# A change to a kernel

A Trainium2 kernel in raw Bass for eight cores. Each change is traced through the code before it is run; then its result is given, and at the end why.

## The inputs

From the reference program:

~~~python
kernel_name = 'mk_sandwich_d1_jaxref_1024_231fb4'
def setup_inputs(seed: int = 0):
    np.random.seed(seed)
    _w = jnp.asarray
    def _L0_attn_setup():
        import jax, jax.numpy as jnp
        import numpy as np
        import math
        N_HEAD = 16
        N_KV_HEAD = 4
        WINDOW = 512
        EPS = 1e-06
        def _rotate_half(t):
            t1, t2 = jnp.split(t, 2, axis=-1)
            return jnp.concatenate([-t2, t1], axis=-1)
        def _rope_tables(T, head_dim):
            theta = 1.0 / 10000.0 ** (jnp.arange(0, head_dim, 2, dtype=jnp.float32) / head_dim)
            pos = jnp.arange(T, dtype=jnp.float32)
            freqs = jnp.outer(pos, theta)
            cos = jnp.concatenate([jnp.cos(freqs), jnp.cos(freqs)], axis=-1)
            sin = jnp.concatenate([jnp.sin(freqs), jnp.sin(freqs)], axis=-1)
            return (cos, sin)
        key = jax.random.key(seed)
        k1, k2, k3, k4 = jax.random.split(key, 4)
        B, T, C = (1, 2048, 1024)
        kv_out = 2 * N_KV_HEAD * (C // N_HEAD)
        x = jax.random.normal(k1, (B, T, C), dtype=jnp.float32)
        Wq = jax.random.normal(k2, (C, C), dtype=jnp.float32) * 0.02
        Wkv = jax.random.normal(k3, (kv_out, C), dtype=jnp.float32) * 0.02
        Wproj = jax.random.normal(k4, (C, C), dtype=jnp.float32) * 0.02
        return {'x': x, 'Wq': Wq, 'Wkv': Wkv, 'Wproj': Wproj}
    _L0_attn_in = _L0_attn_setup()
    def _L0_ffn_setup():
        import jax, jax.numpy as jnp
        import numpy as np
        B, S, D = (4, 2048, 1024)
        N_EXPERTS, EXPERT_SIZE = (16, 256)
        WIDTH = N_EXPERTS * EXPERT_SIZE
        key = jax.random.key(seed)
        k_x, k_w1, k_w2, k_g = jax.random.split(key, 4)
        x = jax.random.normal(k_x, (B, S, D), dtype=jnp.float32)
        w1 = jax.random.normal(k_w1, (D, WIDTH), dtype=jnp.float32) / np.sqrt(D).astype(np.float32)
        b1 = jnp.zeros((WIDTH,), dtype=jnp.float32)
        w2 = jax.random.normal(k_w2, (WIDTH, D), dtype=jnp.float32) / np.sqrt(WIDTH).astype(np.float32)
        b2 = jnp.zeros((D,), dtype=jnp.float32)
        return {'x': x, 'w1': w1, 'b1': b1, 'w2': w2, 'b2': b2}
    _L0_ffn_in = _L0_ffn_setup()
    _d = {
        "L0_attn_x": _L0_attn_in["x"],
        "L0_attn_Wq": _L0_attn_in["Wq"],
        "L0_attn_Wkv": _L0_attn_in["Wkv"],
        "L0_attn_Wproj": _L0_attn_in["Wproj"],
        "L0_ffn_w1": _L0_ffn_in["w1"],
        "L0_ffn_b1": _L0_ffn_in["b1"],
        "L0_ffn_w2": _L0_ffn_in["w2"],
        "L0_ffn_b2": _L0_ffn_in["b2"],
    }
    _x0 = _d["L0_attn_x"]
    _d["L0_attn_x"] = jax.random.normal(jax.random.fold_in(jax.random.key(seed), 1), (16, 2048, 1024), dtype=_x0.dtype)
    del _x0
    return _d
~~~

## The kernel

This version passes the check below.

~~~python
import contextlib
import numpy as np
import ml_dtypes
import concourse.bass as bass
import concourse.mybir as mybir
from concourse.bass_utils import run_bass_kernel_spmd
F32 = mybir.dt.float32
BF16 = mybir.dt.bfloat16
AF = mybir.ActivationFunctionType
OP = mybir.AluOpType
AX = mybir.AxisListType
NCORES = 8
SEQS = 2
T = 2048
D = 1024
NT = T // 128
H = 16
KVH = 4
HD = 64
WIN = 512
DFF = 4096
MFF = DFF // 128
LNEPS = 1e-5
QKEPS = 1e-6
PERM = [0, 4, 1, 5, 2, 6, 3, 7, 8, 12, 9, 13, 10, 14, 11, 15]
NTILES = SEQS * NT
NSUPER = NTILES // 4
QK = D + 256
BT = 2
NBLK = NTILES // BT
BW = 128 * BT
MPG = 512 // BW
GROUPS = MFF // MPG
POSITIONS = 10
F_POS = (0, 1, 3, 4, 6, 7, 8, 9)
F_LAG = 4
F_START = F_LAG
W2_SLOT = 10
NF = NTILES * 8
F_KEPT = NF - 32
ORDER = list(range(NTILES - 4, NTILES)) + list(range(NTILES - 4))
def chunks_of(i):
    t = i % NT
    n = min(t, 4) + 1
    back = [0] + ([n - 1] if n > 1 else []) + list(range(1, n - 1))
    return [i - b for b in back]
def steps_of(i):
    return 2 * len(chunks_of(i)) if i < NTILES else 0
STEP0 = [sum(steps_of(j) for j in range(i)) for i in range(NTILES + 1)]
def step_at(i, p):
    n = len(chunks_of(i)) if i < NTILES else 0
    return p // 5 * n + p % 5 if p % 5 < n else None
def is_masked(i, s):
    c = s % len(chunks_of(i))
    return c == 0 or (c == 1 and i % NT >= 4)
def half_end(k):
    i = k // 2
    return STEP0[i] + (steps_of(i) // 2) * (k % 2 + 1)
TILE_OF = [i for i in range(NTILES) for _ in range(steps_of(i))]
FIRST = [s % len(chunks_of(i)) == 0 for i in range(NTILES) for s in range(steps_of(i))]
VALUES_AT = [POSITIONS * i + p + (2 if p % 5 == 0 else 1)
             for i in range(NTILES) for p in range(POSITIONS) if step_at(i, p) is not None]
ENDED_AT = {VALUES_AT[half_end(k) - 1] + 1: k for k in range(2 * NTILES)}
MASKS = [0]
for _i in range(NTILES):
    for _s in range(steps_of(_i)):
        MASKS.append(MASKS[-1] + int(is_masked(_i, _s)))
SEMS = (
    "d_c", "d_m", "d_cs", "d_wkv", "d_wq0", "d_wq1", "d_wp", "d_w1", "d_w2", "d_w2b", "d_b2",
    "d_xa0", "d_xa1", "d_xr0", "d_xr1", "d_xr2", "d_x1w0", "d_x1w1", "d_x1w2", "d_h0", "d_h1",
    "d_hb0", "d_hb1", "d_x10", "d_x11", "d_x12", "d_o0", "d_o1",
    "p_t1", "p_kv", "p_q", "p_t2", "p_s", "p_av", "p_pj", "p_t3", "p_f", "p_ff",
    "a_sq", "a_qn", "a_exp", "a_r", "a_f", "a_ln1", "a_ln2", "a_ln3", "a_ln4",
    "v_const", "v_ln1", "v_ln2", "v_ln3", "v_ln4", "v_t1", "v_ss", "v_qkn", "v_rope", "v_t2",
    "v_mask", "v_y", "v_pj", "v_t3", "v_z", "v_out",
    "g_ln1", "g_x1", "g_ln3",
)
def build_nc():
    nc = bass.Bass("TRN2", target_bir_lowering=False)
    x_d = nc.dram_tensor("x", [NTILES, 128, D], F32, kind="ExternalInput").ap()
    wq_d = nc.dram_tensor("wq", [128, 8192], F32, kind="ExternalInput").ap()
    wkv_d = nc.dram_tensor("wkv", [128, 4096], F32, kind="ExternalInput").ap()
    wp_d = nc.dram_tensor("wp", [128, 8192], F32, kind="ExternalInput").ap()
    w1_d = nc.dram_tensor("w1", [128, 32768], F32, kind="ExternalInput").ap()
    w2_d = nc.dram_tensor("w2", [128, 32768], F32, kind="ExternalInput").ap()
    b1_d = nc.dram_tensor("b1f", [128, MFF], F32, kind="ExternalInput").ap()
    b2_d = nc.dram_tensor("b2bc", [128, D], F32, kind="ExternalInput").ap()
    cos_d = nc.dram_tensor("cost", [128, NT * HD], F32, kind="ExternalInput").ap()
    sin_d = nc.dram_tensor("sint", [128, NT * HD], F32, kind="ExternalInput").ap()
    ident_d = nc.dram_tensor("ident", [128, 128], BF16, kind="ExternalInput").ap()
    masks_d = nc.dram_tensor("masks", [128, 256], BF16, kind="ExternalInput").ap()
    x1_d = nc.dram_tensor("x1s", [NTILES, 128, D], F32, kind="Internal").ap()
    w2b_d = nc.dram_tensor("w2b", [128, 32768], BF16, kind="Internal").ap()
    h_d = nc.dram_tensor("hs", [NBLK, 128, MFF * BW], BF16, kind="Internal").ap()
    y_d = nc.dram_tensor("y", [NTILES, 128, D], F32, kind="ExternalOutput").ap()
    with contextlib.ExitStack() as ctx:
        first = contextlib.ExitStack()
        def sb(name, shape, dt, stack=ctx):
            return stack.enter_context(nc.sbuf_tensor("sb_" + name, shape, dt))
        def ps(name, shape):
            return ctx.enter_context(nc.psum_tensor(name, shape, F32))
        w1 = sb("w1", [128, 32768], BF16)
        hst = [sb(f"hst{p}", [128, 2048], BF16) for p in range(2)]
        ln3T = [sb(f"ln3T{p}", [128, 8 * BW], BF16) for p in range(2)]
        xr = [sb(f"xr{p}", [128, D], F32) for p in range(3)]
        ln3 = sb("ln3", [128, D], BF16)
        b1f = sb("b1f", [128, MFF], F32)
        st = sb("st", [128, 160], F32)
        ident = sb("ident", [128, 128], BF16)
        epsc = sb("epsc", [128, 1], F32)
        wkv = sb("wkv", [128, 4096], BF16, first)
        wq = sb("wq", [128, 8192], BF16, first)
        cost = sb("cost", [128, NT * HD], BF16, first)
        sint = sb("sint", [128, NT * HD], BF16, first)
        sq = sb("sq", [128, QK], BF16, first)
        qn = sb("qn", [128, QK], BF16, first)
        qs = sb("qs", [128, QK], BF16, first)
        qr = sb("qr", [128, QK], BF16, first)
        xa = [sb(f"xa{p}", [128, D], F32, first) for p in range(2)]
        ln1 = sb("ln1", [128, D], BF16, first)
        lnT = [sb(f"lnT{p}", [128, D], BF16, first) for p in range(2)]
        wp = sb("wp", [128, 8192], BF16, first)
        qT = [sb(f"qT{p}", [128, D], BF16, first) for p in range(2)]
        KT = sb("KT", [128, 6 * 256], BF16, first)
        VR = sb("VR", [128, 6 * 512], BF16, first)
        E = [sb(f"E{p}", [128, 1024], BF16, first) for p in range(4)]
        rs = [sb(f"rs{p}", [128, 512], F32, first) for p in range(2)]
        yT = [sb(f"yT{p}", [128, D], BF16, first) for p in range(2)]
        masks = sb("masks", [128, 256], BF16, first)
        first.close()
        hb0 = sb("hb0", [128, MFF * 512], BF16)
        w2 = sb("w2", [128, 32768], BF16)
        hb = [hb0[:, :], w1[:, 0:16384]]
        after = w1[:, 16384:32768].bitcast(F32)
        x1r = [after[:, p * D:(p + 1) * D] for p in range(3)]
        z = [after[:, (3 + p) * D:(4 + p) * D] for p in range(2)]
        b2r = after[:, 5 * D:6 * D]
        SS = ps("SS", [128, 1024])
        YS = ps("YS", [128, 1024])
        DK = ps("DK", [128, 512])
        DQ0 = ps("DQ0", [128, 512])
        DQ1 = ps("DQ1", [128, 512])
        FB = ps("FB", [128, 512])
        t1_dq = DQ0[:, :].bitcast(BF16)
        t1_fb = FB[:, :].bitcast(BF16)
        def t1_bank(j):
            return t1_fb if 2 <= j < F_START + 2 else t1_dq
        t2_ps = DQ1[:, :].bitcast(BF16)
        t3_end = SS[:, 0:512].bitcast(BF16)
        def t3_bank(j):
            return t2_ps if j + 2 < NTILES else t3_end
        S = {s: ctx.enter_context(nc.semaphore(s)) for s in SEMS}
        def stats(ln, i):
            base = 48 * (ln - 1) + 16 * (i % 2) if ln < 4 else 16 * (i % 2)
            return (st[:, base:base + 6], st[:, base + 6:base + 12], st[:, base:base + 12],
                    st[:, base + 12:base + 14], st[:, base + 14:base + 15], st[:, base + 15:base + 16])
        ss = st[:, 140:160]
        heads = lambda ap, g: ap.rearrange("p (g w) -> p g w", g=g)
        def kv_bank(j):
            return FB if j == 1 else DK
        t2_first = YS[:, 0:512].bitcast(BF16)
        def t2_bank(j):
            return t2_first if j == 0 else t2_ps
        def f_of(i, p):
            if i < F_LAG or p not in F_POS:
                return None
            return 8 * (i - F_LAG) + F_POS.index(p)
        F_TWO = 8 * (NTILES - F_LAG)
        def f_bank(f):
            return DQ1 if f >= F_TWO and f % 2 == 1 else FB
        def sync_program(e):
            def load_xa(j):
                if j >= 2:
                    e.wait_ge(S["g_ln1"], j - 1)
                e.dma_start(out=xa[j % 2][:], in_=x_d[j]).then_inc(S[f"d_xa{j % 2}"], 16)
            def load_xr(j):
                if j >= 3:
                    e.wait_ge(S["g_ln3"], j - 2)
                    e.wait_ge(S[f"d_x1w{j % 3}"], 16 * (j // 3))
                e.dma_start(out=xr[j % 3][:], in_=x_d[j]).then_inc(S[f"d_xr{j % 3}"], 16)
            def store_x1(j):
                e.wait_ge(S["g_x1"], j + 1)
                e.dma_start(out=x1_d[j], in_=xr[j % 3][:]).then_inc(S[f"d_x1w{j % 3}"], 16)
            def spill_h(b):
                e.wait_ge(S["a_f"], 4 * b + 4)
                blk, part = divmod(b, 2 * BT)
                e.dma_start(out=h_d[blk, :, part * 2048:(part + 1) * 2048],
                            in_=hst[b % 2][:]).then_inc(S[f"d_h{b % 2}"], 16)
            load_xa(0)
            load_xa(1)
            for i in range(NTILES + F_LAG):
                for j in (2, 3) if i == 0 else (i + 3,):
                    if j < NTILES:
                        load_xa(j)
                if i == 1:
                    load_xr(0)
                if 1 <= i < NTILES:
                    load_xr(i)
                if F_LAG <= i < F_LAG + NTILES - 4:
                    spill_h(2 * (i - F_LAG))
                if 1 <= i <= NTILES:
                    store_x1(i - 1)
                if F_LAG <= i < F_LAG + NTILES - 4:
                    spill_h(2 * (i - F_LAG) + 1)
            def load_x1(j):
                if j >= 3:
                    e.wait_ge(S["v_out"], j - 2)
                e.dma_start(out=x1r[j % 3], in_=x1_d[ORDER[j]]).then_inc(S[f"d_x1{j % 3}"], 16)
            for p in range(3):
                e.wait_ge(S[f"d_x1w{p}"], 16 * ((NTILES + 2 - p) // 3))
            e.wait_ge(S["p_f"], NF)
            e.dma_start(out=b2r, in_=b2_d).then_inc(S["d_b2"], 16)
            for j in range(3):
                load_x1(j)
            for j in range(NTILES):
                e.wait_ge(S["v_out"], j + 1)
                e.dma_start(out=y_d[ORDER[j]], in_=z[j % 2]).then_inc(S[f"d_o{j % 2}"], 16)
                if j + 3 < NTILES:
                    load_x1(j + 3)
            for p in range(2):
                e.wait_ge(S[f"d_o{p}"], 16 * (NTILES // 2))
        def pool_program(e):
            def w1_part(i):
                e.dma_start(out=w1[:, i * 8192:(i + 1) * 8192],
                            in_=w1_d[:, i * 8192:(i + 1) * 8192]).then_inc(S["d_w1"], 16)
            def w2_cast(i):
                e.dma_start(out=w2b_d[:, i * 4096:(i + 1) * 4096],
                            in_=w2_d[:, i * 4096:(i + 1) * 4096]).then_inc(S["d_w2b"], 16)
            def w2_part(i):
                e.dma_start(out=w2[:, i * 8192:(i + 1) * 8192],
                            in_=w2b_d[:, i * 8192:(i + 1) * 8192]).then_inc(S["d_w2"], 16)
            def ln1_out(j):
                _, _, _, _, rstd, nm = stats(1, j)
                e.wait_ge(S["a_ln1"], j + 1)
                if j >= 1:
                    e.wait_ge(S["p_t1"], j)
                e.tensor_scalar(ln1[:], xa[j % 2][:], nm, rstd, OP.add, OP.mult).then_inc(S["g_ln1"], 1)
            def x1_add(j):
                _, _, _, _, _, nm = stats(2, j)
                e.wait_ge(S["v_pj"], 2 * j + 2)
                e.tensor_scalar(xr[j % 3][:], xr[j % 3][:], nm, 1.0, OP.add, OP.mult).then_inc(S["g_x1"], 1)
            def ln3_out(j):
                _, _, _, _, rstd, nm = stats(3, j)
                e.wait_ge(S["a_ln3"], j + 1)
                if j >= 1:
                    e.wait_ge(S["p_t3"], j)
                e.tensor_scalar(ln3[:], xr[j % 3][:], nm, rstd, OP.add, OP.mult).then_inc(S["g_ln3"], 1)
            e.dma_start(out=ident[:], in_=ident_d).then_inc(S["d_c"], 16)
            e.dma_start(out=wkv[:], in_=wkv_d).then_inc(S["d_wkv"], 16)
            for half in range(2):
                e.dma_start(out=wq[:, half * 4096:(half + 1) * 4096],
                            in_=wq_d[:, half * 4096:(half + 1) * 4096]).then_inc(S[f"d_wq{half}"], 16)
            e.dma_start(out=cost[:], in_=cos_d).then_inc(S["d_cs"], 16)
            e.dma_start(out=sint[:], in_=sin_d).then_inc(S["d_cs"], 16)
            e.dma_start(out=masks[:], in_=masks_d).then_inc(S["d_m"], 16)
            e.dma_start(out=b1f[:], in_=b1_d).then_inc(S["d_m"], 16)
            ln1_out(0)
            e.dma_start(out=wp[:], in_=wp_d).then_inc(S["d_wp"], 16)
            ln1_out(1)
            for i in range(4):
                w1_part(i)
            for i in range(NTILES + 1):
                if i + 2 < NTILES:
                    ln1_out(i + 2)
                if W2_SLOT <= i < W2_SLOT + 8:
                    w2_cast(i - W2_SLOT)
                if i == NTILES - 1:
                    e.wait_ge(S["p_q"], 2 * NTILES)
                    e.wait_ge(S["p_t2"], 2 * NTILES)
                    e.wait_ge(S["d_w2b"], 128)
                    w2_part(0)
                if 1 <= i <= NTILES:
                    x1_add(i - 1)
                    ln3_out(i - 1)
                if i == NTILES:
                    e.wait_ge(S["p_pj"], 2 * NTILES)
                    w2_part(1)
                    w2_part(2)
                    w2_part(3)
            def load_h(q):
                sup = q - 1
                sup_done = 16 * (4 * (sup + 1))
                e.wait_ge(S["d_h0"], sup_done)
                e.wait_ge(S["d_h1"], sup_done)
                if q == 1:
                    e.wait_ge(S["p_f"], NF)
                else:
                    e.wait_ge(S["p_ff"], 8 * (q - 1))
                e.dma_start(out=hb[q % 2].rearrange("p (b w) -> p b w", b=4 // BT),
                            in_=h_d[sup * (4 // BT):(sup + 1) * (4 // BT)].rearrange("b p w -> p b w")
                            ).then_inc(S[f"d_hb{q % 2}"], 16)
            for q in range(1, NSUPER):
                load_h(q)
            e.wait_ge(S["d_hb1"], 16 * (NSUPER // 2))
        def pe_program(e):
            def t1(j):
                e.wait_ge(S["g_ln1"], j + 1)
                if j == 1:
                    e.wait_ge(S["v_t1"], 1)
                if 2 <= j < F_START + 2:
                    e.wait_ge(S["v_qkn"], 4)
                    e.wait_ge(S["v_t1"], j)
                elif j >= 2:
                    e.wait_ge(S["v_qkn"], 3 * j - 1)
                    e.wait_ge(S["v_pj"], 2 * (j - 2))
                t1_ps = t1_bank(j)
                for c in range(8):
                    ins = e.transpose(t1_ps[:, c * 128:(c + 1) * 128], ln1[:, c * 128:(c + 1) * 128], ident[:])
                ins.then_inc(S["p_t1"], 1)
            def kv(j):
                e.wait_ge(S["v_t1"], j + 1)
                if j >= 3:
                    e.wait_ge(S["v_pj"], 2 * (j - 2) - 1)
                for c in range(8):
                    ins = e.matmul(kv_bank(j)[:, :], lnT[j % 2][:, c * 128:(c + 1) * 128], wkv[:, c * 512:(c + 1) * 512],
                                   start=(c == 0), stop=(c == 7))
                ins.then_inc(S["p_kv"], 1)
            def q(j, half):
                if half == 0 and j >= 3:
                    e.wait_ge(S["v_pj"], 2 * (j - 2))
                if j == 1:
                    e.wait_ge(S["v_qkn"], 2 + half)
                if half == 1 and j >= 2:
                    e.wait_ge(S["v_t2"], 2 * j)
                bank = (DQ0, DQ1)[half]
                for c in range(8):
                    off = half * 4096 + c * 512
                    ins = e.matmul(bank[:, :], lnT[j % 2][:, c * 128:(c + 1) * 128], wq[:, off:off + 512],
                                   start=(c == 0), stop=(c == 7))
                ins.then_inc(S["p_q"], 1)
            def t2(j, part):
                if part == 0:
                    e.wait_ge(S["v_rope"], j + 1)
                    if j >= 3:
                        e.wait_ge(S["v_t3"], j - 2)
                    cols = (0, 1, 2, 3, 8, 9)
                else:
                    e.wait_ge(S["v_t2"], 2 * j + 1)
                    cols = (4, 5, 6, 7)
                for n, c in enumerate(cols):
                    ins = e.transpose(t2_bank(j)[:, n * 128:(n + 1) * 128], qr[:, c * 128:(c + 1) * 128], ident[:])
                ins.then_inc(S["p_t2"], 1)
            def scores(i, s):
                ch = chunks_of(i)
                half, j = s // len(ch), ch[s % len(ch)]
                n = STEP0[i] + s
                e.wait_ge(S["v_t2"], 2 * i + 1 + half)
                if n > 0:
                    e.wait_ge(S["a_exp"], n)
                for h in range(2):
                    ins = e.matmul(SS[:, h * 512:(h + 1) * 512],
                                   KT[h * 64:(h + 1) * 64, (j % 6) * 256 + half * 128:(j % 6) * 256 + half * 128 + 128],
                                   qT[i % 2][h * 64:(h + 1) * 64, half * 512:(half + 1) * 512],
                                   start=True, stop=True)
                ins.then_inc(S["p_s"], 1)
            def attend(n):
                i = TILE_OF[n]
                s = n - STEP0[i]
                ch = chunks_of(i)
                half, c = s // len(ch), s % len(ch)
                j = ch[c]
                if is_masked(i, s):
                    e.wait_ge(S["v_mask"], MASKS[n + 1])
                else:
                    e.wait_ge(S["a_exp"], n + 1)
                if n == 0:
                    e.wait_ge(S["v_t2"], 2)
                if c == 0 and 2 * i + half > 0:
                    e.wait_ge(S["v_y"], 2 * i + half)
                for h in range(2):
                    o = (j % 6) * 512 + (2 * half + h) * 128
                    ins = e.matmul(YS[:, h * 512:(h + 1) * 512], VR[:, o:o + 128],
                                   E[n % 4][:, h * 512:(h + 1) * 512],
                                   start=(c == 0), stop=(c == len(ch) - 1))
                ins.then_inc(S["p_av"], 1)
            def proj(j, half):
                if half == 0:
                    e.wait_ge(S["v_y"], 2 * j + 2)
                if j == 0 and half == 0:
                    e.wait_ge(S["d_wp"], 16)
                e.wait_ge(S["v_qkn"], 3 * min(j + 3, NTILES) - 2 + half)
                bank = (DK, DQ0)[half]
                for c in range(8):
                    off = c * 1024 + half * 512
                    ins = e.matmul(bank[:, :], yT[j % 2][:, c * 128:(c + 1) * 128], wp[:, off:off + 512],
                                   start=(c == 0), stop=(c == 7))
                ins.then_inc(S["p_pj"], 1)
            def t3_out(j):
                e.wait_ge(S["g_ln3"], j + 1)
                if j + 2 < NTILES:
                    e.wait_ge(S["v_qkn"], 3 * min(j + 4, NTILES))
                    e.wait_ge(S["v_t2"], 2 * min(j + 3, NTILES))
                else:
                    e.wait_ge(S["a_exp"], STEP0[NTILES])
                    e.wait_ge(S["v_t3"], j)
                t3_ps = t3_bank(j)
                for c in range(8):
                    ins = e.transpose(t3_ps[:, c * 128:(c + 1) * 128], ln3[:, c * 128:(c + 1) * 128], ident[:])
                ins.then_inc(S["p_t3"], 1)
            def ffn1(f):
                blk, g = divmod(f, GROUPS)
                if f == 0:
                    e.wait_ge(S["d_w1"], 64)
                e.wait_ge(S["v_t3"], BT * (blk + 1))
                if f == F_TWO + 1:
                    e.wait_ge(S["v_t2"], 2 * NTILES)
                if f > 0:
                    e.wait_ge(S["a_f"], f if f <= F_TWO else f - 1)
                for k in range(MPG):
                    m = g * MPG + k
                    for c in range(8):
                        off = (c * 8 + m // 4) * 512 + (m % 4) * 128
                        ins = e.matmul(f_bank(f)[:, k * BW:(k + 1) * BW], w1[:, off:off + 128],
                                       ln3T[blk % 2][:, c * BW:(c + 1) * BW],
                                       start=(c == 0), stop=(c == 7))
                ins.then_inc(S["p_f"], 1)
            def piece(i, p):
                j = i + 1
                if 2 <= j < NTILES:
                    if p == 0:
                        kv(j)
                    if p in (1, 2):
                        q(j, p - 1)
                if p == 5 and 1 <= i <= NTILES:
                    proj(i - 1, 0)
                if p == 5 and 2 <= i <= NTILES + 1:
                    t3_out(i - 2)
                if p in (7, 8) and j < NTILES:
                    t2(j, p - 7)
                if p == (4 if i < F_START else 9) and j + 1 < NTILES:
                    t1(j + 1)
                f = f_of(i, p)
                if f is not None:
                    ffn1(f)
                if p == 6 and 1 <= i <= NTILES:
                    proj(i - 1, 1)
            e.wait_ge(S["d_c"], 16)
            e.wait_ge(S["d_wkv"], 16)
            t1(0)
            kv(0)
            t1(1)
            kv(1)
            e.wait_ge(S["d_wq0"], 16)
            q(0, 0)
            e.wait_ge(S["d_wq1"], 16)
            q(0, 1)
            q(1, 0)
            q(1, 1)
            e.wait_ge(S["v_const"], 1)
            t2(0, 0)
            t2(0, 1)
            n = 0
            for i in range(NTILES + F_LAG):
                for p in range(POSITIONS):
                    s = step_at(i, p)
                    if s is not None:
                        scores(i, s)
                    piece(i, p)
                    while n < len(VALUES_AT) and VALUES_AT[n] == POSITIONS * i + p:
                        attend(n)
                        n += 1
            e.wait_ge(S["d_w2"], 64)
            for j in range(NTILES):
                b = j // 4
                if j == 0:
                    e.wait_ge(S["a_f"], NF)
                if b >= 1:
                    e.wait_ge(S[f"d_hb{b % 2}"], 16 * ((b + 1) // 2))
                for half in range(2):
                    if j >= 2:
                        e.wait_ge(S["v_z"], 2 * (j - 2) + half + 1)
                    bank = (SS, YS)[j % 2][:, half * 512:(half + 1) * 512]
                    for m in range(MFF):
                        off = m * 1024 + half * 512
                        at = (j % 4) // BT * (MFF * BW) + m * BW + (j % BT) * 128
                        ins = e.matmul(bank, hb[b % 2][:, at:at + 128],
                                       w2[:, off:off + 512], start=(m == 0), stop=(m == MFF - 1))
                    ins.then_inc(S["p_ff"], 1)
        def act_program(e):
            def rstd_of(ln, j):
                _, _, _, mv, rstd, _ = stats(ln, j)
                e.wait_ge(S[f"v_ln{ln}"], j + 1)
                e.activation(rstd, mv[:, 1:2], AF.Ln, bias=epsc[:])
                e.drain()
                e.activation(rstd, rstd, AF.Exp, scale=-0.5).then_inc(S[f"a_ln{ln}"], 1)
            def squares(j, part):
                if part == 0:
                    e.wait_ge(S["p_kv"], j + 1)
                    if j >= 1:
                        e.wait_ge(S["v_ss"], 3 * j)
                    bank, lo, n = kv_bank(j), D, 256
                else:
                    e.wait_ge(S["p_q"], 2 * j + part)
                    bank, lo, n = (DQ0, DQ1)[part - 1], (part - 1) * 512, 512
                e.activation(sq[:, lo:lo + n], bank[:, 0:n], AF.Square).then_inc(S["a_sq"], 1)
            def norms(j):
                e.wait_ge(S["v_ss"], 3 * j + 3)
                e.activation(ss, ss, AF.Ln)
                e.drain()
                e.activation(ss, ss, AF.Exp, scale=0.5).then_inc(S["a_qn"], 1)
            def exps(i, s):
                n = STEP0[i] + s
                e.wait_ge(S["p_s"], n + 1)
                if n >= 4:
                    e.wait_ge(S["p_av"], n - 3)
                e.activation(E[n % 4][:, :], SS[:, :], AF.Exp, scale=0.125).then_inc(S["a_exp"], 1)
            def recips(k):
                e.wait_ge(S["p_av"], half_end(k))
                if k >= 2:
                    e.wait_ge(S["v_y"], k - 1)
                e.activation(rs[k % 2][0:64, :], YS[64:128, 0:512], AF.Ln)
                e.activation(rs[k % 2][64:128, :], YS[0:64, 512:1024], AF.Ln)
                e.drain()
                e.activation(rs[k % 2][:], rs[k % 2][:], AF.Exp, scale=-1.0).then_inc(S["a_r"], 1)
            def relu(f):
                b = f // 4
                e.wait_ge(S["p_f"], f + 1)
                if f % 4 == 0 and 2 <= b < F_KEPT // 4:
                    e.wait_ge(S[f"d_h{b % 2}"], 16 * (b // 2))
                if f == F_KEPT:
                    e.wait_ge(S["p_q"], 2 * NTILES)
                    e.wait_ge(S["p_t2"], 2 * NTILES)
                for k in range(MPG):
                    m = f % GROUPS * MPG + k
                    if f < F_KEPT:
                        at = (f % 4) * 512 + k * BW
                        dst = hst[b % 2][:, at:at + BW]
                    else:
                        at = (f - F_KEPT) * 512 + k * BW
                        dst = hb0[:, at:at + BW]
                    ins = e.activation(dst, f_bank(f)[:, k * BW:(k + 1) * BW], AF.Relu, bias=b1f[:, m:m + 1])
                ins.then_inc(S["a_f"], 1)
            def piece(i, p):
                j = i + 1
                if j < NTILES:
                    if p in (0, 1, 2):
                        squares(j, p)
                    if p == 3:
                        norms(j)
                if p == 1 and 2 <= i <= NTILES + 1:
                    rstd_of(3, i - 2)
                if p == 1 and i + 2 < NTILES:
                    rstd_of(1, i + 2)
                if p == 7 and 1 <= i <= NTILES:
                    rstd_of(2, i - 1)
                f = f_of(i, p)
                if f is not None:
                    relu(f)
            e.wait_ge(S["v_const"], 1)
            rstd_of(1, 0)
            rstd_of(1, 1)
            for part in range(3):
                squares(0, part)
            norms(0)
            e.wait_ge(S["d_m"], 32)
            for i in range(NTILES + F_LAG):
                for p in range(POSITIONS):
                    s = step_at(i, p)
                    if s is not None:
                        exps(i, s)
                    if POSITIONS * i + p in ENDED_AT:
                        recips(ENDED_AT[POSITIONS * i + p])
                    piece(i, p)
            for j in range(NTILES):
                rstd_of(4, j)
        def dve_program(e):
            def ln_stats(ln, j, src):
                lo, hi, both, mv, _, nm = stats(ln, j)
                e.bn_stats(lo, src[:, 0:512])
                e.bn_stats(hi, src[:, 512:1024])
                e.drain()
                e.bn_aggr(mv, both)
                e.drain()
                e.tensor_scalar(nm, mv[:, 0:1], -1.0, None, OP.mult).then_inc(S[f"v_ln{ln}"], 1)
            def ln1_stats(j):
                e.wait_ge(S[f"d_xa{j % 2}"], 16 * (j // 2 + 1))
                if j >= 2:
                    e.wait_ge(S["g_ln1"], j - 1)
                ln_stats(1, j, xa[j % 2])
            def ln3_stats(j):
                e.wait_ge(S["g_x1"], j + 1)
                if j >= 2:
                    e.wait_ge(S["g_ln3"], j - 1)
                ln_stats(3, j, xr[j % 3])
            def t1_out(j):
                e.wait_ge(S["p_t1"], j + 1)
                e.tensor_copy(lnT[j % 2][:, :], t1_bank(j)[:, :]).then_inc(S["v_t1"], 1)
            def values(j):
                e.wait_ge(S["a_sq"], 3 * j + 1)
                e.wait_ge(S["p_kv"], j + 1)
                slot = VR[:, (j % 6) * 512:(j % 6) * 512 + 512].rearrange("p (u w) -> p u w", u=2)
                vals = kv_bank(j)[:, 256:512].rearrange("p (u w) -> p u w", u=2)
                e.tensor_copy(slot[:, :, 0:64], vals[:, :, 0:64])
                e.tensor_copy(slot[:, :, 192:256], vals[:, :, 64:128])
            def sums(j, part):
                e.wait_ge(S["a_sq"], 3 * j + part + 1)
                if part == 0 and j >= 1:
                    e.wait_ge(S["a_qn"], j)
                lo, n, col, g = ((D, 256, 16, 4), (0, 512, 0, 8), (512, 512, 8, 8))[part]
                e.tensor_reduce(ss[:, col:col + g], heads(sq[:, lo:lo + n], g), AX.X,
                                OP.add).then_inc(S["v_ss"], 1)
            def normalise(j):
                e.wait_ge(S["a_qn"], j + 1)
                e.tensor_scalar(ss, ss, QKEPS, None, OP.add)
                e.drain()
                e.reciprocal(ss, ss)
                e.drain()
                for bank, lo, n, col, g in ((kv_bank(j), D, 256, 16, 4), (DQ0, 0, 512, 0, 8), (DQ1, 512, 512, 8, 8)):
                    e.tensor_tensor(heads(qn[:, lo:lo + n], g), heads(bank[:, 0:n], g),
                                    ss[:, col:col + g].unsqueeze(2).broadcast_to((128, g, HD)),
                                    OP.mult).then_inc(S["v_qkn"], 1)
            def rope(j):
                o = (j % NT) * HD
                e.drain()
                if j >= 1:
                    e.wait_ge(S["p_t2"], 2 * j)
                e.tensor_tensor(heads(qr[:], 20), heads(qn[:], 20),
                                cost[:, o:o + HD].unsqueeze(1).broadcast_to((128, 20, HD)), OP.mult)
                e.tensor_tensor(heads(qs[:], 20)[:, :, 0:32], heads(qn[:], 20)[:, :, 32:64],
                                sint[:, o:o + 32].unsqueeze(1).broadcast_to((128, 20, 32)), OP.mult)
                e.tensor_tensor(heads(qs[:], 20)[:, :, 32:64], heads(qn[:], 20)[:, :, 0:32],
                                sint[:, o + 32:o + 64].unsqueeze(1).broadcast_to((128, 20, 32)), OP.mult)
                e.drain()
                e.tensor_add(qr[:], qr[:], qs[:]).then_inc(S["v_rope"], 1)
            def t2_out(j, part):
                e.wait_ge(S["p_t2"], 2 * j + part + 1)
                if part == 0:
                    o = (j % 6) * 256
                    e.tensor_copy(KT[:, o:o + 256], t2_bank(j)[:, 512:768])
                e.tensor_copy(qT[j % 2][:, part * 512:(part + 1) * 512], t2_bank(j)[:, 0:512]).then_inc(S["v_t2"], 1)
            def mask(i, s):
                n = STEP0[i] + s
                which = s % len(chunks_of(i))
                e.wait_ge(S["a_exp"], n + 1)
                e.tensor_tensor(heads(E[n % 4][:], 8), heads(E[n % 4][:], 8),
                                masks[:, which * 128:(which + 1) * 128].unsqueeze(1).broadcast_to((128, 8, 128)),
                                OP.mult).then_inc(S["v_mask"], 1)
            def y_out(k):
                i, half = divmod(k, 2)
                e.wait_ge(S["a_r"], k + 1)
                if i >= 2:
                    e.wait_ge(S["p_pj"], 2 * (i - 1))
                for h in range(2):
                    rows = slice(h * 64, (h + 1) * 64)
                    ins = e.tensor_tensor(yT[i % 2][rows, half * 512:(half + 1) * 512],
                                          YS[rows, h * 512:(h + 1) * 512], rs[k % 2][rows, :], OP.mult)
                ins.then_inc(S["v_y"], 1)
            def pj_stats(j, half):
                lo, hi, both, mv, _, nm = stats(2, j)
                e.wait_ge(S["p_pj"], 2 * j + half + 1)
                if half == 0:
                    if j >= 2:
                        e.wait_ge(S["g_x1"], j - 1)
                    e.bn_stats(lo, DK[:, :])
                else:
                    e.bn_stats(hi, DQ0[:, :])
                    e.drain()
                    e.bn_aggr(mv, both).then_inc(S["v_ln2"], 1)
            def pj_out(j):
                _, _, _, mv, rstd, nm = stats(2, j)
                e.wait_ge(S["a_ln2"], j + 1)
                e.tensor_scalar(nm, mv[:, 0:1], -1.0, rstd, OP.mult, OP.mult)
                e.wait_ge(S[f"d_xr{j % 3}"], 16 * (j // 3 + 1))
                for half, bank in ((0, DK), (1, DQ0)):
                    part = xr[j % 3][:, half * 512:(half + 1) * 512]
                    e.scalar_tensor_tensor(part, bank[:, :], rstd, part, OP.mult,
                                           OP.add).then_inc(S["v_pj"], 1)
            def t3_out(j):
                e.wait_ge(S["p_t3"], j + 1)
                dst = heads(ln3T[(j // BT) % 2][:], 8)[:, :, (j % BT) * 128:(j % BT) * 128 + 128]
                e.tensor_copy(dst, heads(t3_bank(j)[:, :], 8)).then_inc(S["v_t3"], 1)
            def piece(i, p):
                j = i + 1
                if p == 0 and i + 2 < NTILES:
                    ln1_stats(i + 2)
                if p == 0 and j < NTILES:
                    values(j)
                if p in (0, 1, 2) and j < NTILES:
                    sums(j, p)
                if p == 3 and j < NTILES:
                    normalise(j)
                if p == 4 and j < NTILES:
                    rope(j)
                if p in (5, 6) and 1 <= i <= NTILES:
                    pj_stats(i - 1, p - 5)
                if p == 5 and 2 <= i <= NTILES + 1:
                    t3_out(i - 2)
                if p in (7, 8) and j < NTILES:
                    t2_out(j, p - 7)
                if p == 7 and 1 <= i <= NTILES:
                    pj_out(i - 1)
                if p == 9 and j + 1 < NTILES:
                    t1_out(j + 1)
                if p == 9 and 1 <= i <= NTILES:
                    ln3_stats(i - 1)
            e.memset(VR[:], 1.0)
            e.memset(epsc[:], LNEPS).then_inc(S["v_const"], 1)
            ln1_stats(0)
            ln1_stats(1)
            t1_out(0)
            t1_out(1)
            values(0)
            for part in range(3):
                sums(0, part)
            normalise(0)
            e.wait_ge(S["d_cs"], 32)
            rope(0)
            e.wait_ge(S["d_m"], 32)
            t2_out(0, 0)
            t2_out(0, 1)
            for i in range(NTILES + 2):
                for p in range(POSITIONS):
                    s = step_at(i, p)
                    masked = s is not None and is_masked(i, s)
                    if masked:
                        mask(i, s)
                    if POSITIONS * i + p in ENDED_AT:
                        y_out(ENDED_AT[POSITIONS * i + p])
                    piece(i, p)
            e.wait_ge(S["d_b2"], 16)
            for j in range(NTILES):
                lo, hi, both, mv, rstd, _ = stats(4, j)
                if j >= 2:
                    e.wait_ge(S[f"d_o{j % 2}"], 16 * (j // 2))
                for half, out6 in ((0, lo), (1, hi)):
                    part = z[j % 2][:, half * 512:(half + 1) * 512]
                    e.wait_ge(S["p_ff"], 2 * j + half + 1)
                    e.tensor_tensor(part, (SS, YS)[j % 2][:, half * 512:(half + 1) * 512],
                                    b2r[:, half * 512:(half + 1) * 512], OP.add).then_inc(S["v_z"], 1)
                    e.drain()
                    e.bn_stats(out6, part)
                e.drain()
                e.bn_aggr(mv, both).then_inc(S["v_ln4"], 1)
                e.wait_ge(S["a_ln4"], j + 1)
                e.tensor_scalar(z[j % 2], z[j % 2], mv[:, 0:1], rstd, OP.subtract, OP.mult)
                e.drain()
                e.wait_ge(S[f"d_x1{j % 3}"], 16 * (j // 3 + 1))
                e.tensor_tensor(z[j % 2], z[j % 2], x1r[j % 3], OP.add).then_inc(S["v_out"], 1)
        with nc.Block() as block:
            block.sync(sync_program)
            block.tensor(pe_program)
            block.scalar(act_program)
            block.vector(dve_program)
            block.gpsimd(pool_program)
    return nc
def _host_prep(Wq, Wkv, Wproj, w1, b1, w2, b2, nt=NT):
    f32 = np.float32
    wqT = np.ascontiguousarray(Wq.T).astype(f32, copy=False)
    wqT = wqT.reshape(D, H, HD)[:, PERM, :].reshape(D, D)
    wq_l = np.ascontiguousarray(wqT.reshape(8, 128, 2, 512).transpose(1, 2, 0, 3).reshape(128, 8192))
    wkvT = np.ascontiguousarray(Wkv.T).astype(f32, copy=False)
    wkv_l = np.ascontiguousarray(wkvT.reshape(8, 128, 512).transpose(1, 0, 2).reshape(128, 4096))
    wpT = np.ascontiguousarray(Wproj.T).astype(f32, copy=False)
    wpT = wpT.reshape(H, HD, D)[PERM, :, :].reshape(D, D)
    wp_l = np.ascontiguousarray(wpT.reshape(8, 128, D).transpose(1, 0, 2).reshape(128, 8192))
    w1_l = np.ascontiguousarray(
        w1.reshape(8, 128, 8, 512).transpose(1, 0, 2, 3).reshape(128, 32768))
    w2_l = np.ascontiguousarray(
        w2.reshape(MFF, 128, D).transpose(1, 0, 2).reshape(128, 32768))
    b1_l = np.ascontiguousarray(b1.reshape(MFF, 128).T)
    b2_l = np.ascontiguousarray(np.broadcast_to(b2[None, :], (128, D)))
    theta = (1.0 / 10000.0 ** (np.arange(0, HD, 2, dtype=f32) / HD)).astype(f32)
    pos = np.arange(nt * 128, dtype=f32)
    freqs = np.outer(pos, theta).astype(f32)
    cosv = np.cos(freqs)
    sinv = np.sin(freqs)
    cos_full = np.concatenate([cosv, cosv], axis=1)
    sin_s = np.concatenate([-sinv, sinv], axis=1)
    cos_l = np.ascontiguousarray(
        cos_full.reshape(nt, 128, HD).transpose(1, 0, 2).reshape(128, nt * HD)).astype(f32)
    sin_l = np.ascontiguousarray(
        sin_s.reshape(nt, 128, HD).transpose(1, 0, 2).reshape(128, nt * HD)).astype(f32)
    ident = np.eye(128, dtype=ml_dtypes.bfloat16)
    k = np.arange(128)[:, None]
    q = np.arange(128)[None, :]
    masks = np.concatenate([k <= q, k > q], axis=1).astype(ml_dtypes.bfloat16)
    return dict(wq=wq_l, wkv=wkv_l, wp=wp_l, w1=w1_l, w2=w2_l, b1f=b1_l, b2bc=b2_l,
                cost=cos_l, sint=sin_l, ident=ident, masks=masks)
def kernel(L0_attn_x, L0_attn_Wq, L0_attn_Wkv, L0_attn_Wproj,
           L0_ffn_w1, L0_ffn_b1, L0_ffn_w2, L0_ffn_b2):
    x = np.ascontiguousarray(np.asarray(L0_attn_x, dtype=np.float32))
    B = x.shape[0]
    common = _host_prep(np.asarray(L0_attn_Wq, np.float32),
                        np.asarray(L0_attn_Wkv, np.float32),
                        np.asarray(L0_attn_Wproj, np.float32),
                        np.asarray(L0_ffn_w1, np.float32),
                        np.asarray(L0_ffn_b1, np.float32),
                        np.asarray(L0_ffn_w2, np.float32),
                        np.asarray(L0_ffn_b2, np.float32))
    nc = build_nc()
    in_maps = []
    for c in range(NCORES):
        m = dict(common)
        m["x"] = np.ascontiguousarray(x[c * SEQS:(c + 1) * SEQS]).reshape(NTILES, 128, D)
        in_maps.append(m)
    res = run_bass_kernel_spmd(nc, in_maps, core_ids=list(range(NCORES)))
    out = np.concatenate([r["y"] for r in res.results], axis=0)
    return out.reshape(B, T, D)
~~~

## The check

Each version is built for the chip and then run in the instruction-level simulator with its race detector on. The run must end, and the outputs must be finite and agree with the reference within bounds. A version can fail by a data race, a semaphore race, a deadlock, NaN or inf, wrong values, a read of memory that it has not written, or a refusal by the build. The simulator fills memory that was never written with NaN and refuses most reads of bytes that still belong to an earlier tile. The race detector takes semaphore waits and drains, with what follows from them, as order. Queue order serves between TensorE's matmuls and transposes, except in the row-tile case below; on another engine it does not order a compute instruction's write after an earlier compute instruction's read, whatever the distance. It also counts as data races, when nothing orders them, two engines on one PSUM bank and 32-partition quadrant, reads included; two matmuls from different row tiles of one tiling mode into one bank and quadrant; and two Pool instructions in which different Q7 cores both read or both write the same 16 partitions, the cores being counted from each operand's start partition. A wait on an engine's compute instruction covers its earlier compute instructions. Most reads of SBUF or PSUM bytes last written under another tensor's name are refused, padding included.

## Change 1, to the kernel above

~~~diff
--- before.py
+++ after.py
@@ -72,7 +72,7 @@
     "p_t1", "p_kv", "p_q", "p_t2", "p_s", "p_av", "p_pj", "p_t3", "p_f", "p_ff",
     "a_sq", "a_qn", "a_exp", "a_r", "a_f", "a_ln1", "a_ln2", "a_ln3", "a_ln4",
     "v_const", "v_ln1", "v_ln2", "v_ln3", "v_ln4", "v_t1", "v_ss", "v_qkn", "v_rope", "v_t2",
-    "v_mask", "v_y", "v_pj", "v_t3", "v_z", "v_out",
+    "v_mask", "v_y", "v_pj", "v_t3", "v_f", "v_z", "v_out",
     "g_ln1", "g_x1", "g_ln3",
 )
 def build_nc():
@@ -183,6 +183,7 @@
                 e.dma_start(out=x1_d[j], in_=xr[j % 3][:]).then_inc(S[f"d_x1w{j % 3}"], 16)
             def spill_h(b):
                 e.wait_ge(S["a_f"], 4 * b + 4)
+                e.wait_ge(S["v_f"], 4 * b + 4)
                 blk, part = divmod(b, 2 * BT)
                 e.dma_start(out=h_d[blk, :, part * 2048:(part + 1) * 2048],
                             in_=hst[b % 2][:]).then_inc(S[f"d_h{b % 2}"], 16)
@@ -406,6 +407,7 @@
                     e.wait_ge(S["v_t2"], 2 * NTILES)
                 if f > 0:
                     e.wait_ge(S["a_f"], f if f <= F_TWO else f - 1)
+                    e.wait_ge(S["v_f"], f if f <= F_TWO else f - 1)
                 for k in range(MPG):
                     m = g * MPG + k
                     for c in range(8):
@@ -464,6 +466,7 @@
                 b = j // 4
                 if j == 0:
                     e.wait_ge(S["a_f"], NF)
+                    e.wait_ge(S["v_f"], NF)
                 if b >= 1:
                     e.wait_ge(S[f"d_hb{b % 2}"], 16 * ((b + 1) // 2))
                 for half in range(2):
@@ -520,16 +523,10 @@
                 if f == F_KEPT:
                     e.wait_ge(S["p_q"], 2 * NTILES)
                     e.wait_ge(S["p_t2"], 2 * NTILES)
-                for k in range(MPG):
-                    m = f % GROUPS * MPG + k
-                    if f < F_KEPT:
-                        at = (f % 4) * 512 + k * BW
-                        dst = hst[b % 2][:, at:at + BW]
-                    else:
-                        at = (f - F_KEPT) * 512 + k * BW
-                        dst = hb0[:, at:at + BW]
-                    ins = e.activation(dst, f_bank(f)[:, k * BW:(k + 1) * BW], AF.Relu, bias=b1f[:, m:m + 1])
-                ins.then_inc(S["a_f"], 1)
+                m = f % GROUPS * 2
+                at = (f % 4) * 512 if f < F_KEPT else (f - F_KEPT) * 512
+                dst = hst[b % 2][:, at:at + BW] if f < F_KEPT else hb0[:, at:at + BW]
+                e.activation(dst, f_bank(f)[:, 0:BW], AF.Relu, bias=b1f[:, m:m + 1]).then_inc(S["a_f"], 1)
             def piece(i, p):
                 j = i + 1
                 if j < NTILES:
@@ -669,6 +666,19 @@
                 e.wait_ge(S["p_t3"], j + 1)
                 dst = heads(ln3T[(j // BT) % 2][:], 8)[:, :, (j % BT) * 128:(j % BT) * 128 + 128]
                 e.tensor_copy(dst, heads(t3_bank(j)[:, :], 8)).then_inc(S["v_t3"], 1)
+            def relu(f):
+                b = f // 4
+                e.wait_ge(S["p_f"], f + 1)
+                if f % 4 == 0 and 2 <= b < F_KEPT // 4:
+                    e.wait_ge(S[f"d_h{b % 2}"], 16 * (b // 2))
+                if f == F_KEPT:
+                    e.wait_ge(S["p_q"], 2 * NTILES)
+                    e.wait_ge(S["p_t2"], 2 * NTILES)
+                m = f % GROUPS * 2 + 1
+                at = (f % 4) * 512 + BW if f < F_KEPT else (f - F_KEPT) * 512 + BW
+                dst = hst[b % 2][:, at:at + BW] if f < F_KEPT else hb0[:, at:at + BW]
+                e.tensor_scalar(dst, f_bank(f)[:, BW:2 * BW], b1f[:, m:m + 1], 0.0, OP.add,
+                                OP.max).then_inc(S["v_f"], 1)
             def piece(i, p):
                 j = i + 1
                 if p == 0 and i + 2 < NTILES:
@@ -693,6 +703,9 @@
                     t1_out(j + 1)
                 if p == 9 and 1 <= i <= NTILES:
                     ln3_stats(i - 1)
+                f = f_of(i, p)
+                if f is not None:
+                    relu(f)
             e.memset(VR[:], 1.0)
             e.memset(epsc[:], LNEPS).then_inc(S["v_const"], 1)
             ln1_stats(0)
@@ -708,7 +721,7 @@
             e.wait_ge(S["d_m"], 32)
             t2_out(0, 0)
             t2_out(0, 1)
-            for i in range(NTILES + 2):
+            for i in range(NTILES + F_LAG):
                 for p in range(POSITIONS):
                     s = step_at(i, p)
                     masked = s is not None and is_masked(i, s)
~~~

### Trace

1. The diff, in order.
 - `SEMS` gains `"v_f"`.
 - `spill_h` gains `e.wait_ge(S["v_f"], 4 * b + 4)`.
 - `ffn1(f)` gains a wait on `v_f` with the same number as its `a_f` wait.
 - The second phase on TensorE gains `e.wait_ge(S["v_f"], NF)`.
 - ScalarE's `relu(f)` loses its loop over `k`. It now does columns 0:BW of `f_bank(f)` into `hst` or `hb0`, and one `a_f` increment.
 - VectorE gains its own `relu(f)` for columns BW:2*BW, with `v_f`.
 - VectorE's `piece` calls `relu(f)` last.
 - VectorE's main loop runs to `NTILES + F_LAG`.

2. Constants. BT = 2, so BW = 256, MPG = 2 and GROUPS = 16. NTILES = 32, NF = 256, F_KEPT = 224, F_TWO = 8 * 28 = 224. The two halves of a 512-column bank are therefore columns 0:256 and 256:512. With `m = f % GROUPS * 2` on ScalarE and that plus one on VectorE, the m values match the removed loop. For f = 5 the bias columns are 10 and 11, and the destinations in `hst[1]` are 512:768 and 768:1024, as before. For f = 255 in `hb0` they are 15872:16128 and 16128:16384, which fit in 16384 columns.

3. Is the new VectorE operand set legal? The input is fp32 in PSUM, a single tensor. The scalar is `b1f[:, m:m + 1]`, fp32 in SBUF, and 0.0 is an immediate. The output is bf16 in SBUF. `OP.add` then `OP.max` gives max(x + b1, 0), which is Relu with bias. `b1f` is loaded under `d_m`, and VectorE passes `e.wait_ge(S["d_m"], 32)` before its main loop. Nothing here is illegal.

4. Does the extended loop run anything besides `relu`? For i = 34 and 35, `step_at` has n = 0 and gives None. The largest `ENDED_AT` key is near 10 * 32 + 1. In `piece`, `j < NTILES` fails, `1 <= i <= NTILES` fails, and `2 <= i <= NTILES + 1` fails at 34. Only `relu` runs. It is called for i = 4 to 35 with 8 positions each, so `v_f` reaches 256 = NF.

5. Can the added `v_f` waits lock up? `ffn1(f)` with f <= 224 needs `v_f` at f, the increment of `relu(f - 1)`, which VectorE issues at an earlier position after waiting for `p_f` at f.
 - At i = 4, p = 0, f = 0: VectorE finishes `values(5)` and `sums(5, 0)`, then waits for `p_f` at 1. TensorE reaches `ffn1(0)` after `scores` and `kv(5)`; `kv(5)` needs `v_t1` at 6 and `v_pj` at 5, from earlier positions.
 - At i = 10, p = 6: before `relu`, VectorE does `y_out` and `pj_stats(9, 1)`, the latter needing `p_pj` at 20. TensorE issues `ffn1` and then `proj(9, 1)`, while that `ffn1` needs only the `relu` of p = 4. No loop.
 - At p = 9 `t1_out` needs `p_t1`, and `t1` is ahead of `ffn1` in TensorE's `piece`.
 - `t3_out` at p = 5 precedes the `v_t3` users of the next block: f = 16 falls at i = 6 and needs `v_t3` at 4, given at i = 5.
 - For f > 224 the wait is f - 1, since banks alternate between FB and DQ1.
 No cycle appears.

6. Does the store of `hst` still cover both writers? `spill_h(b)` waits for `a_f` and `v_f` at 4 * b + 4, so both halves of all four groups are written. For reuse, VectorE's `relu` waits for `d_h` at f % 4 == 0 with b >= 2: b = 2 waits 16 on `d_h0`, the store of b = 0. Later groups of the same b follow that wait on the same queue. The reuse closes.

7. Does VectorE's first `hb0` write hit live bytes? `hb0` is 32 KiB per partition over the released `first` tensors: `wkv` 8 KiB, `wq` 16, `cost` 2, `sint` 2, `sq` 2.5, and part of `qn`. VectorE waits at f == F_KEPT for `p_q` at 64 and `p_t2` at 64. The last `t2` waits for `v_rope` at 32, whose instruction follows the reads of `qn`, `cost` and `sint`, and the reads of `sq` in `sums` lie earlier still. The wait closes it, and TensorE reads `hb0` only after `a_f` and `v_f` reach NF.

8. Is TensorE's rewrite of FB ordered after both readers? Yes, on a single bank by `a_f` and `v_f` at f. In the alternating stage f = 226 on FB waits for 225, which is `relu(224)` on both engines.

9. What orders the two readers of one bank against each other? ScalarE does `e.wait_ge(S["p_f"], f + 1)` and reads `f_bank(f)[:, 0:BW]`. VectorE does `e.wait_ge(S["p_f"], f + 1)` and reads `f_bank(f)[:, BW:2 * BW]`. FB is [128, 512] fp32, 2 KiB per partition, a single bank, and both operands span all 128 partitions. The column halves are disjoint, yet they lie in the same bank and the same four quadrants. The Trainium skill's PSUM page states that two engines on one bank and quadrant collide, reads against reads and disjoint columns included.

10. Does some other wait order them? First trip, f = 0 at i = 4, p = 0: ScalarE issues `squares(5, 0)` with `a_sq`, then `relu(0)`. VectorE's `sums(5, 0)` waits for that `a_sq`, which precedes ScalarE's `relu(0)` and so says nothing of it. VectorE then goes straight to `relu(0)`. Before `relu(0)` ScalarE waits for nothing from `v_f`, and VectorE nothing from `a_f`. Both are released by the same `p_f` increment.
 Middle trip, f = 52 (i = 10, p = 6): VectorE's `y_out` needs `a_r` from `recips`, which ScalarE issues before `relu`; again the wrong side. Last trip, f = 255: both wait only for `p_f` at 256, on DQ1. The suspicion stands for every f; the removed form had one engine reading both halves.

11. Forecast. Numbers, counts, reuse and progress all check out by steps 2 to 8. The fault is step 9: ScalarE and VectorE read one PSUM bank and quadrant set with no order between them, from f = 0 on, under every schedule the detector considers. It is met before any output could be compared, so a data race by bank conflict is expected.

Verdict before the run: it fails with a data race (chance of passing: 3 in 100).

### Result

The version failed with a data race.

~~~text
PsumBankConflict: PSUM bank conflict (core 0): DVE READ(FB) and the earlier Activation READ(FB) both use PSUM bank 7, partitions 0-31, and nothing orders them: the earlier instruction is Activation instruction #94 and engine DVE is only synchronized with Activation instructions through #93.
Prior Instruction I-12419 : ACT Activation out=[dt.bfloat16@sb_hst0_set:[[2048, 128], [1, 256]]] in=[dt.float32@FB_set:[[512, 128], [1, 256]], dt.float32@sb_b1f_set:[[32, 128], [1, 1]], 1, 0] func=ActivationFunctionType.Relu  update:S[a_f]++1
Current Instruction I-15200 : DVE TensorScalarPtr out=[dt.bfloat16@sb_hst0_set+256:[[2048, 128], [1, 256]]] in=[dt.float32@FB_set+256:[[512, 128], [1, 256]], dt.float32@sb_b1f_set+1:[[32, 128], [1, 1]], 0] op0=AluOpType.add reverse0=False op1=AluOpType.max reverse1=False apply_transpose=False is_tensor_scalar_addr=False is_scalar_tensor_tensor=False is_tensor_tensor_scan=False negate_second_output=False  update:S[v_f]++1
~~~

## Trying a fix

Step 9 already found this fault. Activation's `relu(0)` reads columns 0:256 of `FB` and DVE's `relu(0)` reads 256:512, both in bank 7. DVE is synchronized through Activation #93, one short of the read #94 that updates `a_f`. A DVE wait for `a_f` at `f + 1` supplies the order.

~~~diff
--- before.py
+++ after.py
@@ -675,4 +675,5 @@
                     e.wait_ge(S["p_q"], 2 * NTILES)
                     e.wait_ge(S["p_t2"], 2 * NTILES)
+                e.wait_ge(S["a_f"], f + 1)
                 m = f % GROUPS * 2 + 1
                 at = (f % 4) * 512 + BW if f < F_KEPT else (f - F_KEPT) * 512 + BW
~~~

Each VectorE read now follows ScalarE's read of the same bank, on `FB` and `DQ1` alike, and TensorE rewrites the bank only after `v_f`. The new risk is a cycle: ScalarE's work up to `relu(f)` needs VectorE results from earlier positions only, and its `a_ln2`, `a_r` and `a_sq` updates precede that `relu`. A fault hidden elsewhere, such as in `hb0` reuse, remains possible but looks unlikely. Chance of passing: 92 in 100.

The patched version passed the check.

The run confirms that `e.wait_ge(S["a_f"], f + 1)` orders the two reads and that neither a deadlock nor a hidden fault follows; it was not run on a chip. The patch cures the fault for every f, on both banks. It gives up the overlap of the two halves of one group, but VectorE still does its half. The `a_f` waits beside those on `v_f` now look redundant; no run tested removing them.

## Why change 1 failed

The deciding rule is the one of the Trainium skill's PSUM page: two engines on one bank and 32-partition quadrant collide, reads against reads and disjoint columns included. The kernel before the change was protected because one engine's `for k in range(MPG)` loop read the whole bank.

A chip could be harmed too, where the two reads overlap in time: the page measured ScalarE read with VectorE read raising `PSUM_COLLISION`, readers mostly getting wrong data. This kernel on a chip: not run.

The trace in hindsight. Steps 9 and 10 decided it and hold. Recounted and agreeing: f = 52 at i = 10, p = 6; `p_pj` at 20; `v_t3` at 4 for f = 16; the 30.5 KiB of tensors ahead of `qn` under `hb0`; the last `ENDED_AT` key, 321. The failing run settles that the operands of step 3 build. It stopped before the progress claim of step 5 and the `hb0` reuse of step 7 could be run to the end. The patched version keeps those lines, adds one wait, and ran to the end with both in place. No step rested on left-out lines.

To carry over. When work on one PSUM tile is split between ScalarE and VectorE, count banks and quadrants rather than columns, and look for a wait that orders one engine's access after the other's, even when both only read.
